# A change to a kernel

A Trainium2 kernel in raw Bass for eight cores. Each change is traced through the code before it is run; then its result is given, and at the end why.

## The inputs

From the reference program:

~~~python
kernel_name = 'mk_seq_postln_d1_jaxref_1024_f8151c'
def setup_inputs(seed: int = 0):
    np.random.seed(seed)
    _w = jnp.asarray
    def _L0_attn_setup():
        import jax, jax.numpy as jnp
        import numpy as np
        B, T = (4, 2048)
        D_MODEL = 1024
        N_HEADS = 8
        HEAD_DIM = 256
        KV_LRANK = 64
        def _orthogonalize_per_head(w):
            chunks = w.reshape(N_HEADS, HEAD_DIM, D_MODEL)
            def ns(m):
                A = m @ m.T
                Bm = 1.5 * jnp.eye(HEAD_DIM, dtype=m.dtype) - 0.5 * A
                return Bm @ m
            return jax.vmap(ns)(chunks).reshape(w.shape)
        key = jax.random.key(seed)
        ks = jax.random.split(key, 6)
        def lin(k, out_dim, in_dim):
            bound = 1.0 / np.sqrt(in_dim)
            return jax.random.uniform(k, (out_dim, in_dim), jnp.float32, -bound, bound)
        Wq = _orthogonalize_per_head(lin(ks[0], N_HEADS * HEAD_DIM, D_MODEL))
        return {'x': jax.random.normal(ks[1], (B, T, D_MODEL), jnp.float32), 'Wq': Wq, 'Wkv_down': lin(ks[2], KV_LRANK, D_MODEL), 'Wk_up': lin(ks[3], N_HEADS * HEAD_DIM, KV_LRANK), 'Wv_up': lin(ks[4], N_HEADS * HEAD_DIM, KV_LRANK), 'Wo': lin(ks[5], D_MODEL, N_HEADS * HEAD_DIM)}
    _L0_attn_in = _L0_attn_setup()
    def _L0_ffn_setup():
        import jax, jax.numpy as jnp
        import numpy as np
        LORA_DIM = 16
        LORA_TOKEN_INDEX = 1
        B, S, D, H = (4, 2048, 1024, 4096)
        key = jax.random.key(seed)
        ks = jax.random.split(key, 6)
        x = jax.random.normal(ks[0], (B, S, D), dtype=jnp.float32)
        W1 = jax.random.normal(ks[1], (H, D), dtype=jnp.float32) * 0.02
        b1 = jnp.zeros((H,), dtype=jnp.float32)
        W2 = jax.random.normal(ks[2], (D, H), dtype=jnp.float32) * 0.02
        b2 = jnp.zeros((D,), dtype=jnp.float32)
        scale = jnp.asarray(0.001, dtype=jnp.float32)
        return {'x': x, 'W1': W1, 'b1': b1, 'W2': W2, 'b2': b2, 'scale': scale}
    _L0_ffn_in = _L0_ffn_setup()
    _d = {
        "L0_attn_x": _L0_attn_in["x"],
        "L0_attn_Wq": _L0_attn_in["Wq"],
        "L0_attn_Wkv_down": _L0_attn_in["Wkv_down"],
        "L0_attn_Wk_up": _L0_attn_in["Wk_up"],
        "L0_attn_Wv_up": _L0_attn_in["Wv_up"],
        "L0_attn_Wo": _L0_attn_in["Wo"],
        "L0_ffn_W1": _L0_ffn_in["W1"],
        "L0_ffn_b1": _L0_ffn_in["b1"],
        "L0_ffn_W2": _L0_ffn_in["W2"],
        "L0_ffn_b2": _L0_ffn_in["b2"],
        "L0_ffn_scale": _L0_ffn_in["scale"],
    }
    _x0 = _d["L0_attn_x"]
    _d["L0_attn_x"] = jax.random.normal(jax.random.fold_in(jax.random.key(seed), 1), (8, 2048, 1024), dtype=_x0.dtype)
    del _x0
    return _d
~~~

## The kernel

This version passes the check below. Parts that the changes do not touch are left out, as marked.

~~~python
import numpy as np
import concourse.bass as bass
import concourse.mybir as mybir
from concourse.bass_utils import run_bass_kernel_spmd
F32 = mybir.dt.float32
F32R = mybir.dt.float32r
BF16 = mybir.dt.bfloat16
AF = mybir.ActivationFunctionType
ALU = mybir.AluOpType
AX = mybir.AxisListType
D, T, H, LR, FF = 1024, 2048, 8, 64, 4096
DC = D // 128
QBS = 512
NQB = T // QBS
KC = T // 128
HCN = FF // 128
LN_EPS = 1e-5
U_CLAMP = 80.0
AL = 64.0
NU = 256
NM = 2 * HCN
NT = 32
HS = 5
def ge(e, sem, v):
    if v > 0:
        e.wait_ge(sem, v)
def u_on_act(n):
    return n % 8 in (0, 2, 3, 5, 6)
N_ACT_U = [sum(u_on_act(i) for i in range(n + 1)) for n in range(NU)]
N_DVE_U = [sum(not u_on_act(i) for i in range(n + 1)) for n in range(NU)]
# ... lines 31 to 33 left out
def build_nc():
    nc = bass.Bass("TRN2", target_bir_lowering=False, detect_race_conditions=False)
    def din(name, shape):
        return nc.dram_tensor(name, shape, F32, kind="ExternalInput").ap()
# ... lines 38 to 49 left out
    out = nc.dram_tensor("out", [T, D], F32, kind="ExternalOutput").ap()
    z1d = nc.dram_tensor("z1d", [T, D], F32, kind="Internal").ap()
    evd = nc.dram_tensor("evd", [4, 4, 256], F32, kind="Internal").ap()
    base = 16640
    def at(name, shape, dt, off):
        return nc.alloc_sbuf_tensor_at(name, shape, dt, offset=base + off)
# ... lines 56 to 62 left out
    mv = at("mv", [128, 8, 2], F32, 2816)
    rsd = at("rsd", [128, 8], F32, 2880)
    lnv = at("lnv", [128, 8], F32, 2912)
    sclc = at("sclc", [128, 1], F32, 2944)
    kmx = at("kmx", [128, 4], F32, 2976)
# ... lines 68 to 70 left out
    QS = at("QS", [128, NQB, H, QBS], F32R, 3584)
    WQ = at("WQ", [128, 2, 4, D], F32, 3584)
    AT = at("AT", [128, 4, D], F32, 36352)
    WKU = at("WKU", [128, 16, 128], F32, 52736)
    ZM = at("ZM", [128, 2, DC, 2, 512], F32R, 3584)
    KST = at("KST", [128, T], F32R, 69120)
    KVT = at("KVT", [128, KC, 2, 192], F32R, 77312)
    AM = at("AM", [128, 2, DC, 512], F32R, 101888)
    XM = at("XM", [128, 12, 2, 512], F32R, 134656)
    XR = at("XR", [128, 4, 2, 512], F32, 183808)
    KVS = at("KVS", [64, 2, 512], F32, 200192)
    WKV = at("WKV", [128, DC, LR], F32, 204288)
    WKM = at("WKM", [128, 2, DC, LR], F32R, 206336)
    SQK = at("SQK", [128, 2, 512], BF16, 200192)
    SQ = at("SQ", [128, 2, 512], BF16, 210432)
    KTD = at("KTD", [128, 512], F32, 134656)
    ET = at("ET", [128, 4, 1024], F32, 101888)
    EV = at("EV", [128, 4, 1024], F32R, 101888)
    EU = at("EU", [128, 3, 1024], F32R, 118272)
    DT = at("DT", [128, 512], F32, 130560)
    U32 = at("U32", [128, 512], F32, 132608)
    UM = at("UM", [128, 4, 2, 512], F32R, 134656)
    BT = at("BT", [128, 4, 2, D], F32R, 151040)
    XT = at("XT", [128, 4, D], F32, 183808)
    WO = at("WO", [128, 4, D], F32, 183808)
    ZS0 = at("ZS0", [128, 4, D], F32, 183808)
    WVU = at("WVU", [128, 16, 128], F32, 200192)
    HM = at("HM", [128, HS, 2, 1024], F32R, 69120)
# ... lines 99 to 104 left out
    ACC = at("ACC", [128, 8, D], F32, 151040)
    S = [nc.alloc_psum_tensor("S0", [128, 1024], F32), nc.alloc_psum_tensor("S1", [128, 1024], F32)]
    P4 = [nc.alloc_psum_tensor(f"P{i}", [128, 512], F32) for i in range(4)]
    PU = P4[0:3]
    PY = P4[3]
    def sem(name):
        return nc.alloc_semaphore(name)
# ... lines 112 to 131 left out
    a_exp, a_eu, a_den, a_ua, a_btu, a_rs = (sem("a_exp"), sem("a_eu"), sem("a_den"), sem("a_ua"), sem("a_btu"),
                                            sem("a_rs"))
    a_za, a_gelu, a_ha, a_w1u, a_w2u, a_r2 = (sem("a_za"), sem("a_gelu"), sem("a_ha"), sem("a_w1u"), sem("a_w2u"),
                                             sem("a_r2"))
    v_wk, v_av, v_xq, v_kst, v_km, v_qq, v_qm, v_kt, v_nb = (sem("v_wk"), sem("v_av"), sem("v_xq"), sem("v_kst"),
                                                          sem("v_km"), sem("v_qq"), sem("v_qm"), sem("v_kt"),
                                                          sem("v_nb"))
    v_eu, v_ev, v_rc, v_u32, v_uq, v_btv, v_r1, v_st, v_z, v_zc = (
        sem("v_eu"), sem("v_ev"), sem("v_rc"), sem("v_u32"), sem("v_uq"), sem("v_btv"), sem("v_r1"), sem("v_st"),
        sem("v_z"), sem("v_zc"))
    v_zq, v_w1f, v_w1v, v_w2f, v_w2v, v_hq, v_add, v_s2, v_n2 = (
        sem("v_zq"), sem("v_w1f"), sem("v_w1v"), sem("v_w2f"), sem("v_w2v"), sem("v_hq"), sem("v_add"),
        sem("v_s2"), sem("v_n2"))
    g_c, g_idn = sem("g_c"), sem("g_idn")
    def f(ap):
        return ap.bitcast(F32)
    def xslot(tb, c):
        return (tb * DC + c) % 12
    def z_out(tq, cp, m):
        h, r = tq // 2, (tq % 2) * 256
        return ZM[:, h, 2 * cp:2 * cp + 2, m, r:r + 256]
    def pv_head(n):
        return n // 8
    def hd(i):
        return PU[i % 3]
    def sync_program(e):
        e.dma_start(out=WKU[:], in_=wku).then_inc(s_c0, 16)
        e.dma_start(out=WKV[:], in_=wkv).then_inc(s_c0, 16)
        def load_wq(p):
            for j in range(4):
                e.dma_start(out=WQ[:, p % 2, j, :], in_=wq[p, :, j, :]).then_inc(s_wq[p % 2], 16)
        def load_x(k):
            tb, j = divmod(k, 4)
            ge(e, v_xq, 2 * (k - 4) + 2)
            e.dma_start(out=XR[:, k % 4, :, :], in_=xT[tb, :, 2 * j:2 * j + 2, :]).then_inc(s_x[k % 4], 16)
# ... lines 167 to 182 left out
        for p in range(4):
            if p == 0:
                e.wait_ge(v_xq, 32)
            else:
                e.wait_ge(pe_bt, 2 * p)
            for j in range(4):
                e.dma_start(out=WO[:, j, :], in_=wo[p, :, j, :]).then_inc(s_wo, 16)
        def load_xt(qi):
            for t in range(4):
                r = (qi * 4 + t) * 128
                e.dma_start(out=XT[:, t, :], in_=xtok[r:r + 128, :]).then_inc(s_xt, 16)
# ... lines 194 to 197 left out
        load_xt(1)
        def load_w1(m):
            hc = m % HCN
            s = m % 2
            if m == 0:
                e.wait_ge(pe_bt, 8)
                e.wait_ge(s_zst, 64)
            elif m == 1:
                e.wait_ge(pe_pv, 255)
            else:
                e.wait_ge(v_w1v, m - 1)
            e.dma_start(out=W1R[s][:], in_=w1[hc]).then_inc(s_w1[s], 16)
            tok = 1 + 2 * (hc // 8)
            src = z1d[tok:tok + 1, (hc % 8) * 128:(hc % 8 + 1) * 128]
            e.dma_start(out=e1b[:, s, :], in_=bass.AP(tensor=src.tensor, offset=src.offset,
                                                      ap=[[0, 128], [1, 128]])).then_inc(s_w1[s], 16)
        def load_w2(tau):
            g, half = divmod(tau % 16, 2)
            for k in range(4):
                if tau == 0:
                    if k == 0:
                        e.wait_ge(pe_pv, NU)
                else:
                    e.wait_ge(v_w2v, 4 * (tau - 1) + k + 1)
                e.dma_start(out=W2R[:, k, :], in_=w2[g, half, :, k, :]).then_inc(s_w2[k], 16)
        def load_e2(tau):
            g, half = divmod(tau % 16, 2)
            if tau < 2:
                e.wait_ge(v_uq, 16)
            else:
                e.wait_ge(v_w2f, 8 * (tau - 1))
            if tau == 0:
                e.wait_ge(s_evd, 256)
            for ii in range(2):
                src = evd[2 * half + ii, g // 2, :]
                e.dma_start(out=E2[:, tau % 2, ii * 256:(ii + 1) * 256],
                            in_=bass.AP(tensor=src.tensor, offset=src.offset,
                                        ap=[[0, 128], [1, 256]])).then_inc(s_e2[tau % 2], 16)
        load_w1(0)
        e.wait_ge(s_zst, 128)
        load_xt(2)
        e.wait_ge(s_zst, 192)
        for t in range(8):
            if t >= 4:
                e.wait_ge(pe_zb, 4 * (t // 2 - 1))
            e.dma_start(out=ZS0[:, t % 4, :], in_=z1d[t * 128:(t + 1) * 128, :]).then_inc(s_zs0[(t // 2) % 2], 16)
        load_w1(1)
        load_w2(0)
        e.wait_ge(pe_zb, 16)
        load_xt(3)
        load_e2(0)
        load_w1(2)
        load_e2(1)
        load_w1(3)
        load_w2(1)
        load_w1(4)
        for G in range(16):
            if G == 7:
                load_w1(33)
                load_w2(16)
                load_e2(16)
                load_w2(17)
                load_e2(17)
                load_w1(34)
                load_w1(35)
                load_w1(36)
                continue
            if G == 15:
                break
            load_w1(4 * G + 5)
            load_w1(4 * G + 6)
            load_w2(2 * G + 2)
            load_e2(2 * G + 2)
            load_w2(2 * G + 3)
            load_e2(2 * G + 3)
            load_w1(4 * G + 7)
            if G < 14:
                load_w1(4 * G + 8)
        for t in range(8):
            e.wait_ge(s_out[t], 32)
        e.nop()
    def tensor_program(e):
        def at_pair(p):
            e.wait_ge(s_wq[p % 2], 64 * (p // 2 + 1))
            if p == 0:
                e.wait_ge(s_c0, 32)
            ge(e, a_at, p - 1)
            for half in range(2):
                for j in range(4):
                    mm = e.matmul(S[p % 2][:, half * 512:(half + 1) * 512], WKU[:, 4 * p + j, :],
                                  WQ[:, p % 2, j, half * 512:(half + 1) * 512], start=(j == 0), stop=(j == 3))
            mm.then_inc(pe_at)
        def tr_pair(p):
            e.wait_ge(a_at, p + 1)
            if p == 0:
                e.wait_ge(g_idn, 2)
            for half in range(2):
                b = 2 * p + half
                ge(e, v_av, b - 1)
                for j in range(4):
                    c = 4 * half + j
                    mm = e.transpose(PU[b % 2][:, j * 128:(j + 1) * 128], AT[:, p, c * 128:(c + 1) * 128], idn[:])
                mm.then_inc(pe_tr)
        def kv(tb):
            if tb == 0:
                e.wait_ge(v_wk, 1)
                e.wait_ge(a_wk, 1)
            ge(e, v_kst, tb)
            ge(e, a_sqk, tb)
            ge(e, a_kvs, tb)
            for c in range(DC):
                s = xslot(tb, c)
                e.wait_ge(a_xa, tb * DC + c + 1)
                e.wait_ge(v_xq, tb * DC + c + 1)
                e.matmul(PY[0:64, :], WKM[:, 0, c, :], XM[:, s, 0, :], start=(c == 0), stop=False)
                mm = e.matmul(PY[0:64, :], WKM[:, 1, c, :], XM[:, s, 1, :], start=False, stop=(c == DC - 1))
            mm.then_inc(pe_kv)
        def kn_kt(tb):
            e.wait_ge(a_sqk, tb + 1)
            if tb == 0:
                e.wait_ge(g_c, 6)
            ge(e, v_km, tb)
            e.matmul(PU[2][:], masks[64:128, 1, :], SQK[64:128, tb % 2, :], start=True, stop=True).then_inc(pe_kn)
            e.wait_ge(a_kvs, tb + 1)
            for j in range(4):
                mm = e.transpose(S[1][:, tb * 256 + j * 64:tb * 256 + (j + 1) * 64],
                                 KVS[:, tb % 2, j * 128:(j + 1) * 128], idn[0:64, 0:64])
            mm.then_inc(pe_kt)
        def q(tb, p):
            n = 4 * tb + p
            if n < 2:
                e.wait_ge(v_av, 8)
            else:
                e.wait_ge(v_qq, 2 * (n - 1))
                e.wait_ge(a_sqq, n - 1)
# ... lines 333 to 339 left out
        def qn(n):
            e.wait_ge(a_sqq, n + 1)
            ge(e, v_qm, n)
            e.matmul(S[0][:, 0:512], masks[:, 0, :], SQ[:, n % 2, :], start=True, stop=True)
            e.matmul(S[0][:, 512:1024], masks[:, 1, :], SQ[:, n % 2, :], start=True, stop=True).then_inc(pe_qn)
# ... lines 345 to 378 left out
        def weighted(n):
            hi, kk = pv_head(n), n % 8
            o = 64 if hi % 2 == 0 else 0
            e.wait_ge(v_ev, n + 1)
            if u_on_act(n):
                e.wait_ge(a_eu, N_ACT_U[n])
            if n == 0:
                e.wait_ge(g_c, 6)
                e.wait_ge(v_kt, 4)
                e.wait_ge(a_kt, 2)
            if kk == 0 and hi >= 3:
                e.wait_ge(v_u32, 2 * ((hi - 3) // 2 + 1))
            for j in range(2):
# ... lines 392 to 397 left out
        def bt_half(p, half):
            i = 2 * p + half
            e.wait_ge(s_wo, 64 * (p + 1))
            if i == 0:
                e.wait_ge(s_wvu, 16)
            ge(e, v_btv, i)
            for j in range(4):
                mm = e.matmul(PY[:], WVU[:, 4 * p + j, :], WO[:, j, half * 512:(half + 1) * 512],
                              start=(j == 0), stop=(j == 3))
            mm.then_inc(pe_bt)
# ... lines 408 to 426 left out
        def z1_cols():
            e.wait_ge(v_z, 1)
            e.wait_ge(v_r1, 8)
            for c in range(DC):
                mm = e.transpose(PY[:, c * 32:(c + 1) * 32], XT[0:32, 0, c * 128:(c + 1) * 128], idn[0:32, 0:32])
            mm.then_inc(pe_z1)
        def zb(b, j):
            i = 16 * b + j
            if b == 0:
# ... lines 436 to 443 left out
                src = [ZS0[:, (2 * tq) % 4, :], ZS0[:, (2 * tq + 1) % 4, :]]
            else:
                tq, cp = ZB1[j]
                bank = S[(j // 2) % 2][:, (j % 2) * 512:(j % 2 + 1) * 512]
                if j < 4:
                    e.wait_ge(v_hq, HCN)
                    e.wait_ge(a_ha, HCN)
                else:
                    e.wait_ge(v_zq, i - 3)
                if cp == 0:
# ... lines 454 to 461 left out
        def ffn1(m):
# ... lines 463 to 471 left out
            for c in range(DC):
                for k in range(2):
                    for half in range(2):
                        mm = e.matmul(ps[:, half * 512:(half + 1) * 512], W1M[m % 2][:, k, c, :],
                                      ZM[:, half, c, k, :], start=(c == 0 and k == 0),
                                      stop=(c == DC - 1 and k == 1))
            mm.then_inc(pe_F)
        def ffn2(tau, t):
            i = 8 * tau + t
            G = tau // 2
# ... lines 482 to 486 left out
            if i < 4:
                e.wait_ge(v_r1, 32)
                e.wait_ge(v_u32, 32)
            else:
                e.wait_ge(v_add, i - 3)
            ps = P4[i % 4]
# ... lines 493 to 501 left out
        for n in range(NU + 1):
# ... lines 503 to 505 left out
            if n >= 1:
                weighted(n - 1)
            if qi == 0 and u >= 10 and (u - 10) % 12 in (0, 2) and u < 50:
                bt_half((u - 10) // 12, ((u - 10) % 12) // 2)
            if 1 <= qi <= 3 and 8 <= u <= 22 and u % 2 == 0:
                y_half(qi - 1, (u - 8) // 2)
            if qi == 1 and u == 32:
                z1_cols()
            if qi == 3 and 36 <= u <= 58 and u % 2 == 0:
                zb(0, (u - 36) // 2)
        for j in range(12, 16):
# ... lines 517 to 523 left out
        for G in range(16):
            if G not in (7, 15):
                ffn1(4 * G + 4)
            for t in range(8):
                ffn2(2 * G, t)
                if G == 7 and t in (0, 1, 4, 5):
                    j = 4 * (t // 4) + 2 * (t % 4)
                    zb(1, j)
                    zb(1, j + 1)
            for t in range(8):
                ffn2(2 * G + 1, t)
                if G == 7 and t in (0, 1, 4, 5):
                    j = 8 + 4 * (t // 4) + 2 * (t % 4)
                    zb(1, j)
# ... lines 538 to 544 left out
    def vector_program(e):
        def stt_q(o, a, x):
            return e.scalar_tensor_tensor(o, f(a), -(AL - 1.0), x, op0=ALU.mult, op1=ALU.add)
        def stt_v(o, w, u):
            return e.scalar_tensor_tensor(o, w, AL, f(u), op0=ALU.mult, op1=ALU.subtract)
        def av(b):
            p, half = divmod(b, 2)
            e.wait_ge(a_au, b + 1)
            cs = slice(4 * half, 4 * half + 4)
            pc = slice(p * 128, (p + 1) * 128)
            stt_v(AM[:, 1, cs, pc], PU[b % 2][:].rearrange("p (a b) -> p a b", a=4),
                  AM[:, 0, cs, pc]).then_inc(v_av)
        def xq(tb, c):
            i = tb * DC + c
            e.wait_ge(a_xa, i + 1)
            s = xslot(tb, c)
            stt_q(XM[:, s, 1, :], XM[:, s, 0, :], XR[:, (i // 2) % 4, i % 2, :]).then_inc(v_xq)
        def kst_v(tb):
            e.wait_ge(a_sqk, tb + 1)
            ts = slice(tb * 512, (tb + 1) * 512)
            stt_v(KST[64:128, ts], PY[0:64, :], KST[0:64, ts]).then_inc(v_kst)
        def km(tb):
            e.wait_ge(pe_kn, tb + 1)
            e.reduce_max(kmx[:, tb:tb + 1], PU[2][:], axis=AX.X).then_inc(v_km)
        def kt(i):
            e.wait_ge(a_kt, i + 1)
            src = S[1][:, i * 512:(i + 1) * 512].rearrange("p (a b) -> p a b", a=8)
            ka = KVT[:, 8 * i:8 * i + 8, 0, 64:128]
            td = KTD[:].rearrange("p (a b) -> p a b", a=8)
            if i == 0:
                e.wait_ge(pe_q, 16)
            ge(e, v_kt, 2 * i)
            e.tensor_sub(td, src, f(ka)).then_inc(v_kt)
            e.wait_ge(v_kt, 2 * i + 1)
            e.scalar_tensor_tensor(KVT[:, 8 * i:8 * i + 8, 1, 64:128], td, AL - 1.0, src,
                                   op0=ALU.mult, op1=ALU.add).then_inc(v_kt)
        def q_evac(n):
            tb, p = divmod(n, 4)
            e.wait_ge(a_sqq, n + 1)
            stt_q(QS[64:128, tb, 2 * p, :], QS[0:64, tb, 2 * p, :], PU[n % 2][0:64, :]).then_inc(v_qq)
            stt_q(QS[64:128, tb, 2 * p + 1, :], QS[0:64, tb, 2 * p + 1, :], PU[n % 2][64:128, :]).then_inc(v_qq)
        def qm(n):
            tb, p = divmod(n, 4)
            e.wait_ge(pe_qn, n + 1)
            e.reduce_max(qmx[:, 8 * tb + 2 * p:8 * tb + 2 * p + 2],
                         S[0][:].rearrange("p (a b) -> p a b", a=2), axis=AX.X).then_inc(v_qm)
# ... lines 591 to 599 left out
        for tb in range(NQB):
            kst_v(tb)
            for p in range(4):
                n = 4 * tb + p
                q_evac(n)
                if tb < 3 and p in (1, 3):
                    for c in range(4 if p == 3 else 0, 8 if p == 3 else 4):
                        xq(tb + 1, c)
                if p == 0:
# ... lines 609 to 621 left out
        def unit(n):
            x = ET[:, n % 4, :]
            if not u_on_act(n):
                e.wait_ge(a_exp, n + 1)
                ge(e, pe_pv, n - 2)
                e.tensor_scalar_mul(EU[:, n % 3, :], x, (AL - 1.0) / AL).then_inc(v_eu)
                e.wait_ge(v_eu, N_DVE_U[n])
            else:
                e.wait_ge(a_eu, N_ACT_U[n])
            e.tensor_sub(EV[:, n % 4, :], x, f(EU[:, n % 3, :])).then_inc(v_ev)
        def recip(P, k):
            if k == 0:
                e.wait_ge(a_den, 2 * P + 2)
            cs = slice(k * 128, (k + 1) * 128)
            e.reciprocal(DT[:, cs], DT[:, cs]).then_inc(v_rc)
        def u32(P):
            e.wait_ge(v_rc, 4 * P + 4)
            ge(e, a_ua, P)
            ge(e, v_uq, P)
            for h in range(2):
                ps = slice(h * 64, h * 64 + 64)
                e.tensor_mul(U32[ps, :], hd(2 * P + h)[ps, :], DT[ps, :]).then_inc(v_u32)
        def uq(P):
            e.wait_ge(a_ua, P + 1)
            stt_q(UM[:, P % 4, 1, :], UM[:, P % 4, 0, :], U32[:]).then_inc(v_uq)
        def epilogue(P, k):
            if 2 <= k <= 5:
                recip(P, k - 2)
            if k == 5:
                u32(P)
            if k == (8 if P % 4 == 0 else 6):
                uq(P)
        def btv(i):
            p, half = divmod(i, 2)
            e.wait_ge(a_btu, i + 1)
            hs = slice(half * 512, (half + 1) * 512)
            stt_v(BT[:, p, 1, hs], PY[:], BT[:, p, 0, hs]).then_inc(v_btv)
        def r1(qi, j):
            t, half = divmod(j, 2)
            i = 8 * qi + j
            hs = slice(half * 512, (half + 1) * 512)
            e.wait_ge(pe_y, i + 1)
            e.wait_ge(s_xt, 64 * (qi + 1))
            e.tensor_add(XT[:, t, hs], PY[:], XT[:, t, hs]).then_inc(v_r1)
            e.wait_ge(v_r1, i + 1)
            e.bn_stats(bst[:, t, half, :], XT[:, t, hs]).then_inc(v_st)
            if half == 1:
                e.wait_ge(v_st, 13 * qi + 3 * t + 2)
                e.bn_aggr(mv[:, t, :], bst[:, t, :, :]).then_inc(v_st)
        def var_eps(qi):
            e.wait_ge(v_st, 13 * qi + 12)
            e.tensor_scalar_add(rsd[:, 0:4], mv[:, 0:4, 1], LN_EPS).then_inc(v_st)
        def z_norm(qi, t):
            e.wait_ge(a_rs, 2 * (qi + 1))
            e.tensor_scalar(XT[:, t, :], XT[:, t, :], mv[:, t, 0:1], lnv[:, t:t + 1],
                            op0=ALU.subtract, op1=ALU.mult).then_inc(v_z)
        def z_cols():
            e.wait_ge(pe_z1, 1)
            e.wait_ge(s_c1, 32)
            e.tensor_scalar(oddc[:], PY[:, 0:256].rearrange("p (c t) -> p c t", c=8)[:, :, 2:18:2],
                            sclc[:], None, op0=ALU.mult).then_inc(v_zc)
        def zq(i):
            b, j = divmod(i, 16)
            tq, cp = (ZB0 if b == 0 else ZB1)[j]
            bank = PY[:] if b == 0 else S[(j // 2) % 2][:, (j % 2) * 512:(j % 2 + 1) * 512]
            e.wait_ge(a_za, i + 1)
            stt_q(z_out(tq, cp, 1), z_out(tq, cp, 0), bank.rearrange("p (a b) -> p a b", a=2)).then_inc(v_zq)
        def w1_fold(m):
            hc, s = m % HCN, m % 2
            e.wait_ge(s_w1[s], 32 * (m // 2 + 1))
            if m == 0:
                e.wait_ge(v_zc, 1)
            for c in range(DC):
                fold = e.scalar_tensor_tensor(W1R[s][:, c, :], e1b[:, s, :],
                                              oddc[:, c, hc // 8:hc // 8 + 1], W1R[s][:, c, :],
                                              op0=ALU.mult, op1=ALU.add)
            fold.then_inc(v_w1f)
        def w1_v(m):
            s = m % 2
            e.wait_ge(a_w1u, m + 1)
            stt_v(W1M[s][:, 1, :, :], W1R[s][:], W1M[s][:, 0, :, :]).then_inc(v_w1v)
        def w2_fold(tau, k):
            g, half = divmod(tau % 16, 2)
            hc = 4 * g + k
            e.wait_ge(s_w2[k], 16 * (tau + 1))
            if k == 0:
                e.wait_ge(s_e2[tau % 2], 32 * (tau // 2 + 1))
            for ii in range(2):
                cs = slice(ii * 256, (ii + 1) * 256)
                j = 4 + 2 * half + ii
                e.scalar_tensor_tensor(W2R[:, k, cs], E2[:, tau % 2, cs], oddc[:, hc % 8, j:j + 1],
                                       W2R[:, k, cs], op0=ALU.mult, op1=ALU.add).then_inc(v_w2f)
        def w2_v(tau, k):
            e.wait_ge(a_w2u, 4 * tau + k + 1)
            stt_v(W2M[tau % 2][:, k, 1, :], W2R[:, k, :], W2M[tau % 2][:, k, 0, :]).then_inc(v_w2v)
        def w2_prep(tau):
            w2_fold(tau, 0)
            w2_fold(tau, 1)
            w2_v(tau, 0)
            w2_fold(tau, 2)
            w2_v(tau, 1)
            w2_fold(tau, 3)
            w2_v(tau, 2)
            w2_v(tau, 3)
        def hq(m):
            s = m % HS
            e.wait_ge(a_ha, m + 1)
            stt_q(HM[:, s, 1, :], HM[:, s, 0, :], S[m % 2][:]).then_inc(v_hq)
        def add(tau, t):
            i = 8 * tau + t
            b, half = tau // 16, tau % 2
            hs = slice(half * 512, (half + 1) * 512)
            e.wait_ge(pe_t, i + 1)
            if tau % 16 < 2 and half == 0:
                e.wait_ge(s_b2[t], 16 * (b + 1))
            e.tensor_add(ACC[:, t, hs], P4[i % 4][:], ACC[:, t, hs]).then_inc(v_add)
        def stats2(b, t):
            e.wait_ge(v_add, 8 * (16 * b + 15) + t + 1)
            for half in range(2):
                e.bn_stats(bst[:, t, half, :], ACC[:, t, half * 512:(half + 1) * 512]).then_inc(v_s2)
            e.wait_ge(v_s2, 32 * b + 4 * t + 2)
            e.bn_aggr(mv[:, t, :], bst[:, t, :, :]).then_inc(v_s2)
            e.wait_ge(v_s2, 32 * b + 4 * t + 3)
            e.tensor_scalar_add(rsd[:, t:t + 1], mv[:, t, 1:2], LN_EPS).then_inc(v_s2)
        def norm2(b, t):
            e.wait_ge(a_r2, 2 if b == 0 else 2 + 2 * (t + 1))
            e.tensor_scalar(ACC[:, t, :], ACC[:, t, :], mv[:, t, 0:1], lnv[:, t:t + 1],
                            op0=ALU.subtract, op1=ALU.mult).then_inc(v_n2)
        e.wait_ge(v_nb, 3)
        for n in range(NU):
            qi, u = divmod(n, 64)
            unit(n)
            if n >= 16:
                epilogue(n // 16 - 1, n % 16)
            if qi == 0 and u >= 11 and (u - 11) % 12 in (0, 2) and u < 51:
                btv(2 * ((u - 11) // 12) + ((u - 11) % 12) // 2)
            if qi >= 1 and 9 <= u <= 23 and u % 2 == 1:
                r1(qi - 1, (u - 9) // 2)
            if qi >= 1 and u == 24:
                var_eps(qi - 1)
            if qi >= 1 and 27 <= u <= 30:
                z_norm(qi - 1, u - 27)
            if qi == 1 and u == 33:
                z_cols()
            if qi == 3 and u == 31:
                w1_fold(0)
            if qi == 3 and u == 33:
                w1_v(0)
            if qi == 3 and 37 <= u <= 59 and u % 2 == 1:
                zq((u - 37) // 2)
        for i in range(12, 16):
            zq(i)
        for k in range(2, 6):
            epilogue(15, k)
        w1_fold(1)
        epilogue(15, 6)
        w1_v(1)
        hq(0)
        w1_fold(2)
        for j in range(2):
            r1(3, j)
        w1_v(2)
        for j in range(2, 5):
            r1(3, j)
        hq(1)
        w1_fold(3)
        for j in range(5, 8):
            r1(3, j)
        w1_v(3)
        var_eps(3)
        w2_prep(0)
        for t in range(4):
            z_norm(3, t)
        hq(2)
        w1_fold(4)
        w2_fold(1, 0)
        w1_v(4)
        w2_fold(1, 1)
        w2_v(1, 0)
        w2_fold(1, 2)
        w2_v(1, 1)
        w2_fold(1, 3)
        w2_v(1, 2)
        w2_v(1, 3)
        for G in range(16):
            b = G // 8
            hq(4 * G + 3)
            last = G % 8 == 7
            for t in range(8):
                add(2 * G, t)
                if not last:
                    if t == 0:
                        hq(4 * G + 4)
                    if t == 1:
                        w1_fold(4 * G + 5)
                    if t == 2:
                        w1_v(4 * G + 5)
                    if t == 4:
                        w1_fold(4 * G + 6)
                    if t == 5:
                        w1_v(4 * G + 6)
                elif G == 7:
                    if t in (1, 2, 5, 6):
                        j = 4 * (t // 4) + 2 * ((t - 1) % 4)
                        zq(16 + j)
                        zq(16 + j + 1)
                    if t == 3:
                        w1_fold(33)
                    if t == 4:
                        w1_v(33)
            for t in range(8):
                add(2 * G + 1, t)
                if not last:
                    if t == 0:
                        w2_fold(2 * G + 2, 0)
                    if t == 1:
                        w2_fold(2 * G + 2, 1)
                        w2_v(2 * G + 2, 0)
                    if t == 3:
                        w2_fold(2 * G + 2, 2)
                        w2_v(2 * G + 2, 1)
                    if t == 5:
                        w2_fold(2 * G + 2, 3)
                        w2_v(2 * G + 2, 2)
                    if t == 7:
                        w2_v(2 * G + 2, 3)
                elif G == 7:
                    stats2(0, t)
                    if t in (1, 2, 5, 6):
                        j = 8 + 4 * (t // 4) + 2 * ((t - 1) % 4)
                        zq(16 + j)
                        zq(16 + j + 1)
                else:
                    stats2(1, t)
                    if t >= 1:
                        norm2(1, t - 1)
            if G == 7:
                w2_prep(16)
                for t in range(8):
                    norm2(0, t)
                w2_prep(17)
                hq(32)
                w1_fold(34)
                w1_v(34)
                hq(33)
                w1_fold(35)
                w1_v(35)
                hq(34)
                w1_fold(36)
                w1_v(36)
            elif G < 15:
                w2_prep(2 * G + 3)
                hq(4 * G + 5)
                w1_fold(4 * G + 7)
                w1_v(4 * G + 7)
                hq(4 * G + 6)
                if G < 14:
                    w1_fold(4 * G + 8)
                    w1_v(4 * G + 8)
        norm2(1, 7)
    def scalar_program(e):
        def scaled(o, x, s):
            return e.activation(out=o, in_=x, func=AF.Copy, scale=s)
        def at_copy(p):
            e.wait_ge(pe_at, p + 1)
            scaled(AT[:, p, :], S[p % 2][:], 1.0 / 16.0).then_inc(a_at)
        def au(b):
            p, half = divmod(b, 2)
            e.wait_ge(pe_tr, b + 1)
            scaled(AM[:, 0, 4 * half:4 * half + 4, p * 128:(p + 1) * 128],
                   PU[b % 2][:].rearrange("p (a b) -> p a b", a=4), AL - 1.0).then_inc(a_au)
        def xa(tb, c):
            i = tb * DC + c
            k = i // 2
            if i % 2 == 0:
                e.wait_ge(s_x[k % 4], 16 * (k // 4 + 1))
            if i >= 12:
                ptb = (i - 12) // DC
                e.wait_ge(pe_q, 4 * (ptb + 1))
            scaled(XM[:, xslot(tb, c), 0, :], XR[:, k % 4, i % 2, :], 1.0 / AL).then_inc(a_xa)
        def kv_evac(tb):
            e.wait_ge(pe_kv, tb + 1)
            scaled(KST[0:64, tb * 512:(tb + 1) * 512], PY[0:64, :], AL - 1.0).then_inc(a_kst)
            ge(e, pe_kt, tb - 1)
            scaled(KVS[:, tb % 2, :], PY[0:64, :], 1.0).then_inc(a_kvs)
            ge(e, pe_kn, tb - 1)
            e.activation(out=SQK[64:128, tb % 2, :], in_=PY[0:64, :], func=AF.Square).then_inc(a_sqk)
        def q_evac(n):
            tb, p = divmod(n, 4)
            e.wait_ge(pe_q, n + 1)
            if n == 0:
                e.wait_ge(pe_tr, 8)
            scaled(QS[0:64, tb, 2 * p, :], PU[n % 2][0:64, :], 1.0 / AL).then_inc(a_qa)
            scaled(QS[0:64, tb, 2 * p + 1, :], PU[n % 2][64:128, :], 1.0 / AL).then_inc(a_qa)
            ge(e, pe_qn, n - 1)
            e.activation(out=SQ[:, n % 2, :], in_=PU[n % 2][:], func=AF.Square).then_inc(a_sqq)
        def kt_a(i):
            e.wait_ge(pe_kt, 2 * i + 2)
            if i == 0:
                e.wait_ge(g_c, 6)
            scaled(KVT[:, 8 * i:8 * i + 8, 0, 64:128],
                   S[1][:, i * 512:(i + 1) * 512].rearrange("p (a b) -> p a b", a=8), 1.0).then_inc(a_kt)
        e.wait_ge(s_c0, 32)
        scaled(WKM[:, 0, :, :], WKV[:], AL - 1.0).then_inc(a_wk)
        at_copy(0)
# ... lines 927 to 937 left out
        for tb in range(NQB):
            kv_evac(tb)
            for p in range(4):
                q_evac(4 * tb + p)
                if tb < 3 and p in (1, 3):
                    for c in range(4 if p == 3 else 0, 8 if p == 3 else 4):
                        xa(tb + 1, c)
        kt_a(0)
        kt_a(1)
        def exp(n):
            qi, h = n // 64, (n // 8) % 8
            e.wait_ge(pe_S, n + 1)
            ge(e, pe_pv, n - 3)
            if n == 0:
                e.wait_ge(v_nb, 3)
            e.activation(out=ET[:, n % 4, :], in_=S[n % 2][:], func=AF.Exp,
                         bias=nbias[:, 8 * qi + h:8 * qi + h + 1], scale=1.0).then_inc(a_exp)
        def eu(n):
            e.wait_ge(a_exp, n + 1)
            ge(e, pe_pv, n - 2)
            scaled(EU[:, n % 3, :], ET[:, n % 4, :], (AL - 1.0) / AL).then_inc(a_eu)
        def den(P, h):
            ge(e, v_u32, 2 * P)
            e.wait_ge(pe_pv, 16 * P + 8 * (h + 1))
            src = hd(2 * P + h)[64:128, :] if h == 0 else hd(2 * P + h)[0:64, :]
            scaled(DT[h * 64:h * 64 + 64, :], src, 1.0).then_inc(a_den)
        def ua(P):
            e.wait_ge(v_u32, 2 * P + 2)
            ge(e, pe_y, 8 * (P // 4))
            scaled(UM[:, P % 4, 0, :], U32[:], 1.0 / AL).then_inc(a_ua)
        def btu(i):
            p, half = divmod(i, 2)
            e.wait_ge(pe_bt, i + 1)
            scaled(BT[:, p, 0, half * 512:(half + 1) * 512], PY[:], AL - 1.0).then_inc(a_btu)
        def rstd(qi):
            e.wait_ge(v_st, 13 * qi + 13)
            e.activation(out=rsd[:, 4:8], in_=rsd[:, 0:4], func=AF.Ln).then_inc(a_rs)
            e.wait_ge(a_rs, 2 * qi + 1)
            ge(e, v_z, 4 * qi)
            e.activation(out=lnv[:, 0:4], in_=rsd[:, 4:8], func=AF.Exp, scale=-0.5).then_inc(a_rs)
        def za(i):
            b, j = divmod(i, 16)
            tq, cp = (ZB0 if b == 0 else ZB1)[j]
            bank = PY[:] if b == 0 else S[(j // 2) % 2][:, (j % 2) * 512:(j % 2 + 1) * 512]
            e.wait_ge(pe_zb, i + 1)
            if i == 0:
                e.wait_ge(pe_S, 192)
            if i == 12:
                e.wait_ge(pe_S, NU)
            if i == 16:
                e.wait_ge(pe_F, HCN)
            scaled(z_out(tq, cp, 0), bank.rearrange("p (a b) -> p a b", a=2), 1.0 / AL).then_inc(a_za)
        def gelu_h(m):
            b, hc, s = m // HCN, m % HCN, m % HS
            ps = S[m % 2]
            e.wait_ge(pe_F, m + 1)
            e.activation(out=ps[:], in_=ps[:], func=AF.Gelu, bias=b1s[:, hc:hc + 1]).then_inc(a_gelu)
            e.wait_ge(a_gelu, m + 1)
            if m >= HS:
                e.wait_ge(pe_t, 16 * ((m - HS) // 4 + 1))
            if m == 32:
                e.wait_ge(pe_zb, 32)
            scaled(HM[:, s, 0, :], ps[:], 1.0 / AL).then_inc(a_ha)
        def w1_u(m):
            s = m % 2
            e.wait_ge(v_w1f, m + 1)
            if m == 1:
                e.wait_ge(pe_pv, NU)
            ge(e, pe_F, m - 1)
            scaled(W1M[s][:, 0, :, :], W1R[s][:], AL - 1.0).then_inc(a_w1u)
        def w2_u(tau, k):
            e.wait_ge(v_w2f, 8 * tau + 2 * k + 2)
            if tau == 0:
                e.wait_ge(pe_y, 32)
            elif tau == 1:
                e.wait_ge(s_zst, 256)
            else:
                e.wait_ge(pe_t, 8 * (tau - 1))
            scaled(W2M[tau % 2][:, k, 0, :], W2R[:, k, :], AL - 1.0).then_inc(a_w2u)
        exp(0)
        for n in range(NU):
            qi, u = divmod(n, 64)
            if n + 1 < NU:
                exp(n + 1)
            if u_on_act(n):
                eu(n)
            P, k = n // 16, n % 16
            if k == 10:
                den(P, 0)
            if P >= 1 and k == 1:
                den(P - 1, 1)
            if P >= 1 and k == (8 if (P - 1) % 4 == 0 else 6):
                ua(P - 1)
            if qi == 0 and u >= 11 and (u - 11) % 12 in (0, 2) and u < 51:
                btu(2 * ((u - 11) // 12) + ((u - 11) % 12) // 2)
            if qi >= 1 and u == 25:
                rstd(qi - 1)
            if qi == 3 and u == 32:
                w1_u(0)
            if qi == 3 and 37 <= u <= 59 and u % 2 == 1:
                za((u - 37) // 2)
        for i in range(12, 16):
            za(i)
        den(15, 1)
        w1_u(1)
        ua(15)
        gelu_h(0)
        w1_u(2)
        gelu_h(1)
        w1_u(3)
        rstd(3)
        for k in range(4):
            w2_u(0, k)
        gelu_h(2)
        w1_u(4)
        for k in range(4):
            w2_u(1, k)
        for G in range(16):
            gelu_h(4 * G + 3)
            last = G % 8 == 7
            if not last:
                gelu_h(4 * G + 4)
                w1_u(4 * G + 5)
                w1_u(4 * G + 6)
                for k in range(4):
                    w2_u(2 * G + 2, k)
                for k in range(4):
                    w2_u(2 * G + 3, k)
                gelu_h(4 * G + 5)
                w1_u(4 * G + 7)
                gelu_h(4 * G + 6)
                if G < 14:
                    w1_u(4 * G + 8)
            elif G == 7:
                for i in range(16, 20):
                    za(i)
                w1_u(33)
                for i in range(20, 32):
                    za(i)
                for k in range(4):
                    w2_u(16, k)
                e.wait_ge(v_s2, 32)
                e.activation(out=lnv[:], in_=rsd[:], func=AF.Ln).then_inc(a_r2)
                e.wait_ge(a_r2, 1)
                e.activation(out=lnv[:], in_=lnv[:], func=AF.Exp, scale=-0.5).then_inc(a_r2)
                for k in range(4):
                    w2_u(17, k)
                gelu_h(32)
                w1_u(34)
                gelu_h(33)
                w1_u(35)
                gelu_h(34)
                w1_u(36)
            else:
                for t in range(8):
                    e.wait_ge(v_s2, 32 + 4 * t + 4)
                    e.activation(out=lnv[:, t:t + 1], in_=rsd[:, t:t + 1], func=AF.Ln).then_inc(a_r2)
                    e.wait_ge(a_r2, 2 + 2 * t + 1)
                    e.activation(out=lnv[:, t:t + 1], in_=lnv[:, t:t + 1], func=AF.Exp, scale=-0.5).then_inc(a_r2)
    def gpsimd_program(e):
        kt3 = f(KVT[:]).rearrange("p a b c -> p (a b) c")
        e.memset(idn[:], 0.0).then_inc(g_idn)
        e.wait_ge(g_idn, 1)
        e.affine_select(out=idn[:], in_=idn[:], compare_op=ALU.not_equal, fill=1.0, base=0,
                        pattern=[[-1, 128]], channel_multiplier=1).then_inc(g_idn)
        e.wait_ge(g_idn, 2)
        e.memset(masks[0:64, 0, :], 1.0).then_inc(g_c)
        e.wait_ge(g_c, 1)
        e.memset(masks[64:128, 0, :], 0.0).then_inc(g_c)
        e.wait_ge(g_c, 2)
        e.memset(masks[0:64, 1, :], 0.0).then_inc(g_c)
        e.wait_ge(g_c, 3)
        e.memset(masks[64:128, 1, :], 1.0).then_inc(g_c)
        e.wait_ge(g_c, 4)
        e.memset(kt3[:, :, 0:64], 1.0).then_inc(g_c)
        e.wait_ge(g_c, 5)
        e.memset(kt3[:, :, 128:192], 1.0).then_inc(g_c)
        for qi in range(NQB):
            for t in range(4):
                e.wait_ge(v_z, 4 * qi + t + 1)
                r = (qi * 4 + t) * 128
                e.dma_start(out=z1d[r:r + 128, :], in_=XT[:, t, :]).then_inc(s_zst, 16)
            if qi == 0:
                e.wait_ge(s_zst, 64)
                for i in range(4):
                    for r in range(4):
                        src = z1d[9 + 2 * i:10 + 2 * i, r:D:4]
                        e.dma_start(out=evd[i, r:r + 1, :], in_=src,
                                    allow_slow_non_contiguous=True).then_inc(s_evd, 16)
        def load_acc(b):
            for t in range(8):
                r = (8 * b + t) * 128
                if b == 1:
                    e.wait_ge(s_out[t], 16)
                e.dma_start(out=ACC[:, t, :], in_=z1d[r:r + 128, :]).then_inc(s_acc, 16)
            for t in range(8):
                e.wait_ge(s_acc, 16 * (8 * b + 8))
                e.dma_start(out=ACC[:, t, :], in_=bass.AP(tensor=b2r.tensor, offset=b2r.offset,
                                                         ap=[[0, 128], [1, D]]),
                            accum_op=ALU.add).then_inc(s_b2[t], 16)
        def store_out(b):
            for t in range(8):
                e.wait_ge(v_n2, 8 * b + t + 1)
                r = (8 * b + t) * 128
                e.dma_start(out=out[r:r + 128, :], in_=ACC[:, t, :]).then_inc(s_out[t], 16)
        e.wait_ge(pe_y, 32)
        load_acc(0)
        for tq in range(4):
            if tq == 0:
                e.wait_ge(pe_t, 14 * 8)
            else:
                e.wait_ge(pe_zb, 16 + 4 * tq)
            for tt in range(2):
                r = (8 + 2 * tq + tt) * 128
                e.dma_start(out=ZS1[:, tt, :], in_=z1d[r:r + 128, :]).then_inc(s_zs1, 16)
        store_out(0)
        load_acc(1)
        store_out(1)
# ... lines 1156 to 1162 left out
_NC_CACHE = None
def kernel(L0_attn_x, L0_attn_Wq, L0_attn_Wkv_down, L0_attn_Wk_up, L0_attn_Wv_up,
           L0_attn_Wo, L0_ffn_W1, L0_ffn_b1, L0_ffn_W2, L0_ffn_b2, L0_ffn_scale):
    global _NC_CACHE
    def arr(a):
        return np.asarray(a, dtype=np.float32)
    def padded(wu):
        o = np.zeros((128, 16, 128), np.float32)
        w = arr(wu).reshape(16, 128, LR)
        for fc in range(16):
            k = ((fc // 2) % 2) * 64
            o[:, fc, k:k + 64] = w[fc]
        return o
    x = arr(L0_attn_x)
    B = x.shape[0]
# ... lines 1178 to 1189 left out
    if _NC_CACHE is None:
        _NC_CACHE = build_nc()
# ... lines 1192 to 1199 left out
~~~

## The check

Each version is built for the chip and then run in the instruction-level simulator with its race detector on. The run must end, and the outputs must be finite and agree with the reference within bounds. A version can fail by a data race, a semaphore race, a deadlock, NaN or inf, wrong values, a read of memory that it has not written, or a refusal by the build. The simulator fills memory that was never written with NaN and refuses most reads of bytes that still belong to an earlier tile. The race detector takes semaphore waits and drains, with what follows from them, as order. Queue order serves between TensorE's matmuls and transposes, except in the row-tile case below; on another engine it does not order a compute instruction's write after an earlier compute instruction's read, whatever the distance. It also counts as data races, when nothing orders them, two engines on one PSUM bank and 32-partition quadrant, reads included; two matmuls from different row tiles of one tiling mode into one bank and quadrant; and two Pool instructions in which different Q7 cores both read or both write the same 16 partitions, the cores being counted from each operand's start partition. A wait on an engine's compute instruction covers its earlier compute instructions. Most reads of SBUF or PSUM bytes last written under another tensor's name are refused, padding included.

## Change 1, to the kernel above

~~~diff
--- before.py
+++ after.py
@@ -246,33 +246,26 @@
         e.wait_ge(pe_zb, 16)
         load_xt(3)
         load_e2(0)
+        load_e2(1)
         load_w1(2)
-        load_e2(1)
         load_w1(3)
         load_w2(1)
         load_w1(4)
-        for G in range(16):
-            if G == 7:
-                load_w1(33)
-                load_w2(16)
-                load_e2(16)
-                load_w2(17)
-                load_e2(17)
-                load_w1(34)
-                load_w1(35)
-                load_w1(36)
-                continue
-            if G == 15:
-                break
-            load_w1(4 * G + 5)
-            load_w1(4 * G + 6)
-            load_w2(2 * G + 2)
-            load_e2(2 * G + 2)
-            load_w2(2 * G + 3)
-            load_e2(2 * G + 3)
+        load_w1(5)
+        load_e2(2)
+        load_w2(2)
+        load_w1(6)
+        for G in range(15):
             load_w1(4 * G + 7)
             if G < 14:
                 load_w1(4 * G + 8)
+            load_e2(2 * G + 3)
+            load_w2(2 * G + 3)
+            if G < 14:
+                load_e2(2 * G + 4)
+                load_w2(2 * G + 4)
+                load_w1(4 * G + 9)
+                load_w1(4 * G + 10)
         for t in range(8):
             e.wait_ge(s_out[t], 32)
         e.nop()
@@ -803,81 +796,72 @@
         w2_fold(1, 3)
         w2_v(1, 2)
         w2_v(1, 3)
+        w1_fold(5)
         for G in range(16):
-            b = G // 8
+            last = G == 15
+            turn = G == 7
+            if not last:
+                w1_v(4 * G + 5)
             hq(4 * G + 3)
-            last = G % 8 == 7
+            if not last:
+                w1_fold(4 * G + 6)
+            if not last and not turn:
+                w1_v(4 * G + 6)
+                hq(4 * G + 4)
             for t in range(8):
                 add(2 * G, t)
-                if not last:
-                    if t == 0:
-                        hq(4 * G + 4)
-                    if t == 1:
-                        w1_fold(4 * G + 5)
-                    if t == 2:
-                        w1_v(4 * G + 5)
-                    if t == 4:
-                        w1_fold(4 * G + 6)
-                    if t == 5:
-                        w1_v(4 * G + 6)
-                elif G == 7:
-                    if t in (1, 2, 5, 6):
-                        j = 4 * (t // 4) + 2 * ((t - 1) % 4)
-                        zq(16 + j)
-                        zq(16 + j + 1)
-                    if t == 3:
-                        w1_fold(33)
-                    if t == 4:
-                        w1_v(33)
+                if last:
+                    continue
+                if turn and t in (1, 2, 5, 6):
+                    j = 4 * (t // 4) + 2 * ((t - 1) % 4)
+                    zq(16 + j)
+                    zq(16 + j + 1)
+                if t == 1 and not turn:
+                    w1_fold(4 * G + 7)
+                if t in (3, 4, 5, 6):
+                    w2_fold(2 * G + 2, t - 3)
             for t in range(8):
                 add(2 * G + 1, t)
-                if not last:
-                    if t == 0:
-                        w2_fold(2 * G + 2, 0)
-                    if t == 1:
-                        w2_fold(2 * G + 2, 1)
-                        w2_v(2 * G + 2, 0)
-                    if t == 3:
-                        w2_fold(2 * G + 2, 2)
-                        w2_v(2 * G + 2, 1)
-                    if t == 5:
-                        w2_fold(2 * G + 2, 3)
-                        w2_v(2 * G + 2, 2)
-                    if t == 7:
-                        w2_v(2 * G + 2, 3)
-                elif G == 7:
+                if last:
+                    stats2(1, t)
+                    if t >= 1:
+                        norm2(1, t - 1)
+                    continue
+                if t < 4:
+                    w2_v(2 * G + 2, t)
+                if turn:
                     stats2(0, t)
                     if t in (1, 2, 5, 6):
                         j = 8 + 4 * (t // 4) + 2 * ((t - 1) % 4)
                         zq(16 + j)
                         zq(16 + j + 1)
-                else:
-                    stats2(1, t)
-                    if t >= 1:
-                        norm2(1, t - 1)
-            if G == 7:
-                w2_prep(16)
+                elif t == 4 and G < 14:
+                    w1_fold(4 * G + 8)
+                if not turn and t >= 5:
+                    w2_fold(2 * G + 3, t - 5)
+            if last:
+                continue
+            if turn:
                 for t in range(8):
                     norm2(0, t)
-                w2_prep(17)
-                hq(32)
-                w1_fold(34)
-                w1_v(34)
-                hq(33)
-                w1_fold(35)
-                w1_v(35)
-                hq(34)
-                w1_fold(36)
-                w1_v(36)
-            elif G < 15:
-                w2_prep(2 * G + 3)
-                hq(4 * G + 5)
+                for k in range(3):
+                    w2_fold(2 * G + 3, k)
+            w2_fold(2 * G + 3, 3)
+            for k in range(4):
+                w2_v(2 * G + 3, k)
+            if turn:
+                w1_v(4 * G + 6)
+                hq(4 * G + 4)
                 w1_fold(4 * G + 7)
-                w1_v(4 * G + 7)
-                hq(4 * G + 6)
-                if G < 14:
-                    w1_fold(4 * G + 8)
-                    w1_v(4 * G + 8)
+            w1_v(4 * G + 7)
+            hq(4 * G + 5)
+            if turn:
+                w1_fold(4 * G + 8)
+            if G < 14:
+                w1_v(4 * G + 8)
+            hq(4 * G + 6)
+            if G < 14:
+                w1_fold(4 * G + 9)
         norm2(1, 7)
     def scalar_program(e):
         def scaled(o, x, s):
@@ -1053,47 +1037,50 @@
         for k in range(4):
             w2_u(1, k)
         for G in range(16):
+            last = G == 15
+            turn = G == 7
+            if not last:
+                w1_u(4 * G + 5)
             gelu_h(4 * G + 3)
-            last = G % 8 == 7
-            if not last:
-                gelu_h(4 * G + 4)
-                w1_u(4 * G + 5)
-                w1_u(4 * G + 6)
-                for k in range(4):
-                    w2_u(2 * G + 2, k)
-                for k in range(4):
-                    w2_u(2 * G + 3, k)
-                gelu_h(4 * G + 5)
-                w1_u(4 * G + 7)
-                gelu_h(4 * G + 6)
-                if G < 14:
-                    w1_u(4 * G + 8)
-            elif G == 7:
-                for i in range(16, 20):
-                    za(i)
-                w1_u(33)
-                for i in range(20, 32):
-                    za(i)
-                for k in range(4):
-                    w2_u(16, k)
-                e.wait_ge(v_s2, 32)
-                e.activation(out=lnv[:], in_=rsd[:], func=AF.Ln).then_inc(a_r2)
-                e.wait_ge(a_r2, 1)
-                e.activation(out=lnv[:], in_=lnv[:], func=AF.Exp, scale=-0.5).then_inc(a_r2)
-                for k in range(4):
-                    w2_u(17, k)
-                gelu_h(32)
-                w1_u(34)
-                gelu_h(33)
-                w1_u(35)
-                gelu_h(34)
-                w1_u(36)
-            else:
+            if last:
                 for t in range(8):
                     e.wait_ge(v_s2, 32 + 4 * t + 4)
                     e.activation(out=lnv[:, t:t + 1], in_=rsd[:, t:t + 1], func=AF.Ln).then_inc(a_r2)
                     e.wait_ge(a_r2, 2 + 2 * t + 1)
                     e.activation(out=lnv[:, t:t + 1], in_=lnv[:, t:t + 1], func=AF.Exp, scale=-0.5).then_inc(a_r2)
+                continue
+            if not turn:
+                w1_u(4 * G + 6)
+                gelu_h(4 * G + 4)
+            else:
+                for i in range(16, 24):
+                    za(i)
+            if turn:
+                w2_u(2 * G + 2, 0)
+                w2_u(2 * G + 2, 1)
+                for i in range(24, 28):
+                    za(i)
+                w2_u(2 * G + 2, 2)
+                w2_u(2 * G + 2, 3)
+                for i in range(28, 32):
+                    za(i)
+                e.wait_ge(v_s2, 32)
+                e.activation(out=lnv[:], in_=rsd[:], func=AF.Ln).then_inc(a_r2)
+                e.wait_ge(a_r2, 1)
+                e.activation(out=lnv[:], in_=lnv[:], func=AF.Exp, scale=-0.5).then_inc(a_r2)
+            else:
+                for k in range(4):
+                    w2_u(2 * G + 2, k)
+            for k in range(4):
+                w2_u(2 * G + 3, k)
+            if turn:
+                w1_u(4 * G + 6)
+                gelu_h(4 * G + 4)
+            w1_u(4 * G + 7)
+            gelu_h(4 * G + 5)
+            if G < 14:
+                w1_u(4 * G + 8)
+            gelu_h(4 * G + 6)
     def gpsimd_program(e):
         kt3 = f(KVT[:]).rearrange("p a b c -> p (a b) c")
         e.memset(idn[:], 0.0).then_inc(g_idn)
~~~

### Trace

1. Hunks in order.
 - `sync_program`: `load_e2(1)` moves ahead of `load_w1(2)`. `load_w1(5)`, `load_e2(2)`, `load_w2(2)` and `load_w1(6)` come before the loop. The loop runs G = 0..14 with no separate G == 7 branch. Buffers: W1R, e1b, E2, W2R; semaphores s_w1, s_e2, s_w2.
 - `vector_program`: `w1_fold(5)` before the loop; folds and v-passes of W1 and W2 reordered around `add`, `hq`, `zq`, with a `turn` case at G == 7. Semaphores v_w1f, v_w1v, v_w2f, v_w2v, v_hq.
 - `scalar_program`: `w1_u`, `gelu_h`, `w2_u`, `za` reordered to match. Semaphores a_w1u, a_w2u, a_ha, a_za, a_r2.
 - No buffer, shape or operand is new. The TensorE and Pool programs are unchanged.

2. Prologue of the sync queue. `load_e2(0)` and `load_e2(1)` both wait `v_uq` 16, so moving the second up adds no new condition. `load_w1(5)` waits `v_w1v >= 4`, that is `w1_v(3)`, which precedes `w2_prep(0)`. `load_e2(2)` waits `v_w2f >= 8`, the folds of tau 0. `load_w2(2)` waits `v_w2v >= 5..8`, the v-passes of tau 1, all before the vector loop. `load_w1(6)` waits `v_w1v >= 5`, `w1_v(4)`, also before the loop. `w1_fold(5)` needs only `load_w1(5)`, so the loop is reached.

3. G = 0 on the three queues. Does `w1_u(5)` ahead of `gelu_h(3)` block? It waits `v_w1f >= 6` (`w1_fold(5)`, done) and `pe_F >= 4` (`ffn1(3)`, issued before `ffn1(4)` judging by the numbering; the issuing lines are left out). `w1_v(5)` and `hq(3)` follow. `w1_fold(6)` has its load. `w1_u(6)` waits `pe_F >= 5`, `ffn1(4)`, at the head of the PE's G = 0 trip; the waits inside `ffn1` are left out. `gelu_h(4)` has m < HS and adds no `pe_t` wait.

4. Rest of G = 0. Sync: `load_w1(7)` waits 6 = `w1_v(5)`; `load_w1(8)` waits 7 = `w1_v(6)`, which at G = 0 runs before the adds. `load_e2(3)` waits `v_w2f >= 16`; `load_w2(3)` waits `v_w2v >= 9..12`, given by `w2_v(2, t)` at t = 0..3 of the second half. Folds of tau 3 start at t = 5, so their data can arrive. `load_e2(4)` waits 24 and `load_w2(4)` waits 13..16, both met by the end of the trip. `load_w1(9)` waits 8, `load_w1(10)` waits 9, met by `w1_v(7)` and `w1_v(8)`, and `w1_fold(9)` comes last. No cycle shows in an ordinary trip.

5. Overwrites in the ordinary trip. `load_w1(m)` refills W1R[m % 2] and e1b only after `w1_v(m-2)`, which itself waited for `w1_u(m-2)` and followed the fold. `w1_u(m)` keeps `ge(e, pe_F, m - 1)`, so W1M[m % 2] is free. `load_w2(tau)` waits the v-pass of tau-1 for each k, `load_e2(tau)` the folds of tau-2, and `w2_u(tau)` keeps `pe_t >= 8 * (tau - 1)`. These reuses are ordered.

6. Last trip before the turn, G = 6. Sync issues W1 31 and 32, E2 15, W2 15, E2 16, W2 16, W1 33 and 34. `load_w1(33)` waits 32 (`w1_v(31)`), `load_w1(34)` waits 33 (`w1_v(32)`). Vector ends the trip with `w1_v(31)`, `hq(29)`, `w1_v(32)`, `hq(30)`, `w1_fold(33)`. All are met, with `v_w1v` at 33.

7. G = 7, first part. Vector: `w1_v(33)` raises `v_w1v` to 34, then `hq(31)`, then `w1_fold(34)`. The line `if not last and not turn:` skips `w1_v(34)`, so the count stays 34. ScalarE likewise skips `w1_u(34)` and runs `za(16)` to `za(23)`. Can the interleave of `za` and `w2_u(16, k)` lock? `w2_u(16, 0)` wants `pe_t >= 120`, tau 14 done; `za(27)` precedes `w2_u(16, 2)` and wants `pe_zb` 28. The zb before it, i = 27, wants `v_zq >= 24`, which `zq(23)` gives in the first half. `w2_v(16, 2)` at t = 2 is therefore reachable, and `w2_u(16, 3)` comes before `za(28)`. That interleave closes.

8. G = 7 in the sync queue: `load_w1(35)` waits `v_w1v >= 34`, met by `w1_v(33)`. Next is `load_w1(36)`, since G < 14. It takes `e.wait_ge(v_w1v, m - 1)`, so 35, which only `w1_v(34)` supplies. Behind it on the same queue stand `load_e2(17)` and `load_w2(17)`. Does anything the vector queue needs before `w1_v(34)` sit behind that wait?

9. Vector after its second half at G = 7: `norm2(0, t)` for eight t, waiting `a_r2 >= 2`. ScalarE gives that after `v_s2` 32, which the eight `stats2` calls reach. Then `w2_fold(2 * G + 3, k)`, so tau 17. `w2_fold(17, 0)` waits `s_w2[0] >= 16 * 18 = 288`. Loads of tau 0..16 on k = 0 amount to 17 × 16 = 272. The missing 16 come from `load_w2(17)`, behind the wait of step 8. It also wants `s_e2[1] >= 32 * 9 = 288`; the odd tau 1..15 give 8 × 32 = 256, the rest coming from `load_e2(17)`, behind the same wait.

10. `w1_v(34)` stands after `w2_fold(17, 3)` and four `w2_v(17, k)` in the vector program. So sync waits for `w1_v(34)`, and vector waits for `load_w2(17)` before it can reach `w1_v(34)`. ScalarE is held at `w2_u(17, 0)` on `v_w2f >= 138`, where the count is 136. No other engine increments `v_w1v` or `s_w2`. The old branch issued W2 17 and E2 17 ahead of W1 34 to 36, which is how it avoided this order.

11. The cycle depends on no timing: both waits are fixed by program order on their queues, and the counts fall short on every schedule. The ordinary trips of G = 0..6 show no fault ahead of it in the printed lines. The forecast is a hang in the trip G = 7, the sync queue at `load_w1(36)` and the vector queue at `w2_fold(17, 0)`.

Verdict before the run: it deadlocks (chance of passing: 3 in 100).

### Result

The version deadlocked.

~~~text
DeadlockException: Deadlock detected!
simulate(): machine quiescent with 5 timeline(s) still parked — deadlock:
  Core 0: DVE waits for SP, SP waits for DVE.
  Core 0: DVE is stuck at I-11531 (EventSemaphore, just before kernel.py:705): s_w2_0 (Sem126) is 272 and must be >= 288. SP I-507 (DMACopy, kernel.py:222) would add 16, but comes 7 instructions after I-500, where SP is stuck; 14 more instructions would add to it.
  Core 0: SP is stuck at I-500 (EventSemaphore, just before kernel.py:209): v_w1v (Sem199) is 34 and must be >= 35. DVE I-11553 (TensorScalarPtr, kernel.py:542) would add 1, but comes 22 instructions after I-11531, where DVE is stuck; 29 more instructions would add to it.
  Core 0: PE is stuck at I-6591 (EventSemaphore, just after kernel.py:468): v_w1v (Sem199) is 34 and must be >= 35. DVE I-11553 (TensorScalarPtr, kernel.py:542) would add 1, but comes 22 instructions after I-11531, where DVE is stuck; 29 more instructions would add to it.
  Core 0: ACT is stuck at I-14714 (EventSemaphore, just before kernel.py:868): v_w2f (Sem200) is 136 and must be >= 138. DVE I-11533 (TensorScalarPtr, kernel.py:705) would add 1, but comes 2 instructions after I-11531, where DVE is stuck; 119 more instructions would add to it.
  Core 0: PL is stuck at I-15330 (EventSemaphore, just before kernel.py:1129): v_n2 (Sem205) is 8 and must be >= 9. DVE I-12498 (TensorScalarPtr, kernel.py:741) would add 1, but comes 967 instructions after I-11531, where DVE is stuck; 7 more instructions would add to it.
~~~

## Trying a fix

Steps 8 to 10 found this cycle: SP I-500 is `load_w1(36)`, with `v_w1v` 34 of 35, and DVE I-11531 is `w2_fold(17, 0)`, with `s_w2_0` 272 of 288. At G == 7 only, `load_e2(17)` and `load_w2(17)` must precede `load_w1(36)`.

~~~diff
--- before.py
+++ after.py
@@ -258,8 +258,10 @@
         for G in range(15):
             load_w1(4 * G + 7)
-            if G < 14:
+            if G < 14 and G != 7:
                 load_w1(4 * G + 8)
             load_e2(2 * G + 3)
             load_w2(2 * G + 3)
+            if G == 7:
+                load_w1(4 * G + 8)
             if G < 14:
                 load_e2(2 * G + 4)
~~~

`load_e2(17)` waits `v_w2f` 128 and `load_w2(17)` waits `v_w2v` 65 to 68, all raised before `w2_fold(17, 0)`. `w1_v(34)` then gives the 35 for `load_w1(36)`, still ahead of `w1_fold(36)`. No load is lost or repeated, and the totals hold. Trips 8 to 14 repeat the ordinary order, and trip 15 issues no load. The risk left is the turn's tail, where the PE's waits are left out and a hidden fault could show. Chance of passing: 88 in 100.

The patched version passed the check.

The pass confirms that the turn completes with `load_w1(36)` after `load_w2(17)`, and that no later fault shows in the simulator; the patched version was not run on a chip. The patch cures the cycle. It adds no new condition for `load_w1(36)`, which has to wait for `w1_v(34)` anyway, and keeps the rest of the change. By the printed waits, moving `load_w1(4 * G + 8)` below `load_w2(2 * G + 3)` in every trip would also break the cycle (not run).

## Why change 1 failed

The rule that decides the case is in the code: on queues of fixed order, two waits lock when each sits ahead of the increment that the other needs. Before the change the separate `if G == 7:` branch in `sync_program` protected these lines, because it issued W2 17 and E2 17 ahead of W1 34 to 36. A chip would hang too; the hang page of the Trainium skill lists an unsatisfiable set of semaphore waits as a cause (not run).

The trace in hindsight. The forecast of a hang was right. Steps 8 to 10 decided it, and they hold. The ScalarE counts in step 10 are those of the message. The `s_e2[1]` counts of step 9 agree with the code, but the message does not reach that wait.

Step 3 rested partly on left-out lines, the waits inside `ffn1` and the PE lines that issue `ffn1(3)`. The stop at G = 7 settles that the trips before it do not hang, and the pass of the patched version settles that the rest of the reordering, which it keeps, holds under the check.

To carry over. When loads on one in-order queue are reordered and a consumer's pass is deferred in a special trip, check in that trip that no load waiting for the deferred pass is queued ahead of a load which the work before that pass needs.
